# A change to a kernel

A Trainium2 kernel in raw Bass. Each change is traced through the code before it is run; then its result is given, and at the end why.

## The inputs

From the reference program:

~~~python
kernel_name = 'mk_cond_resid_d1_seqx_r4_d7d879'
_drawn_inputs = setup_inputs
def setup_inputs(seed: int=0):
    np.random.seed(seed)
    _w = jnp.asarray
    def _rec_inputs():
        import jax
        import jax.numpy as jnp
        _rk = jax.random.key(seed)
        x = -0.0005207 + 1.001 * jax.random.normal(jax.random.fold_in(_rk, 1), (16, 256, 256), jnp.float32)
        _lenS = 256 - jax.random.randint(jax.random.fold_in(_rk, 7), (16,), 0, max(1, 256 // 4) + 1, jnp.int32)
        _lenS2 = 256 - jax.random.randint(jax.random.fold_in(_rk, 8), (16,), 0, max(1, 256 // 4) + 1, jnp.int32)
        fside_Bx8_0 = jax.random.uniform(jax.random.fold_in(_rk, 11), (16, 8), jnp.float32, 0.0, 0.556406)
        condB_sharedgateprob = jax.random.uniform(jax.random.fold_in(_rk, 12), (16,), jnp.float32, 0.0, 0.794948)
        return (x, fside_Bx8_0, condB_sharedgateprob)
    x, fside_Bx8_0, condB_sharedgateprob = _rec_inputs()
    def _L0_cond_setup():
        import jax, jax.numpy as jnp
        import numpy as np
        E, B, S, D, F = (8, 2, 256, 256, 1024)
        key = jax.random.key(seed)
        ks = jax.random.split(key, 9)
        sc_d = 1.0 / np.sqrt(D)
        sc_f = 1.0 / np.sqrt(F)
        hidden_states = jax.random.normal(ks[0], (B, S, D), dtype=jnp.float32)
        gating_probs = jax.nn.softmax(jax.random.normal(ks[1], (B, E), dtype=jnp.float32), axis=-1)
        shared_gate_prob = jax.nn.sigmoid(jax.random.normal(ks[2], (B, 1), dtype=jnp.float32))
        Wg = jax.random.normal(ks[3], (E, D, F), dtype=jnp.float32) * sc_d
        Wu = jax.random.normal(ks[4], (E, D, F), dtype=jnp.float32) * sc_d
        Wd = jax.random.normal(ks[5], (E, F, D), dtype=jnp.float32) * sc_f
        Sg = jax.random.normal(ks[6], (D, F), dtype=jnp.float32) * sc_d
        Su = jax.random.normal(ks[7], (D, F), dtype=jnp.float32) * sc_d
        Sd = jax.random.normal(ks[8], (F, D), dtype=jnp.float32) * sc_f
        return {'hidden_states': hidden_states, 'gating_probs': gating_probs, 'shared_gate_prob': shared_gate_prob, 'Wg': Wg, 'Wu': Wu, 'Wd': Wd, 'Sg': Sg, 'Su': Su, 'Sd': Sd}
    _L0_cond_all = _L0_cond_setup()
    _L0_cond_in = {k: v for k, v in _L0_cond_all.items() if k in ('Wg', 'Wu', 'Wd', 'Sg', 'Su', 'Sd')}
    del _L0_cond_all
    return {'x': x, 'fside_Bx8_0': fside_Bx8_0, 'condB_sharedgateprob': condB_sharedgateprob, 'L0_cond_Wg': _L0_cond_in['Wg'], 'L0_cond_Wu': _L0_cond_in['Wu'], 'L0_cond_Wd': _L0_cond_in['Wd'], 'L0_cond_Sg': _L0_cond_in['Sg'], 'L0_cond_Su': _L0_cond_in['Su'], 'L0_cond_Sd': _L0_cond_in['Sd']}
def setup_inputs(seed=0):
    import zlib
    import numpy as np
    out = dict(_drawn_inputs(seed))
    spreads = {}
    factors = {}
    for name, (base, spread) in spreads.items():
        noise = np.random.default_rng([zlib.crc32(name.encode()), seed]).standard_normal(out[name].shape)
        drawn = base * np.exp(spread * noise) if base else spread * noise
        out[name] = jnp.asarray(drawn.astype(out[name].dtype))
    for name, factor in factors.items():
        out[name] = (out[name] * factor).astype(out[name].dtype)
    return out
~~~

## The kernel

This version passes the check below. Parts that the changes do not touch are left out, as marked.

~~~python
from contextlib import ExitStack
import concourse.bass as bass
from concourse import mybir
F32 = mybir.dt.float32
F32R = mybir.dt.float32r
ALU = mybir.AluOpType
ACT = mybir.ActivationFunctionType
P = 128
TOKENS = 512
P = 128
TOKENS = 512
SLOTS = 4
AHEAD = 2
D0, D1, A11, A12, S3, A22, S1, S2, S4 = range(9)
A21 = S3
FORMS = 9
RAW_BLOCKS = 4
GATE_FORMS = 7
DA11, DA12, DA22, DS1, DS2, DS3, DS4 = range(7)
B11, T1, B21, T2, B22, T3, T4 = range(7)
X_FORMS = 7
X_SUM_AT = {2: T1, 4: T2, 6: T3, 8: T4}
X_HI_AT = {6: B11, 8: T1, 10: B21, 12: T2, 14: B22, 16: T3, 18: T4}
X_LO_AT = {10: B11, 12: T1, 14: B21, 16: T2, 18: B22, 20: T3, 22: T4}
X_EXPERTS = 3
U3_EXPERT = 3
OPENING_EXPERTS = 4
OPENING_DELAY = 8
HI_IN_UNIT = {7: 9}
HI_BEHIND_UNIT = {1: 3, 2: 4, 3: 5, 4: 6, 5: 7, 6: 8}
DOWN_HI_IN_UNIT = {2: 0, 5: 2, 6: 3, 7: 4}
DOWN_HI_BEHIND_UNIT = {3: 1}
FIRST_X_HI = (B11, T1, B21, B22, T2, T3, T4)
SUM_OF = {T1: 0, T2: 1, T3: 2, T4: 3}
H_AT = {B11: 0, T1: 2, B22: 4, B21: 6, T2: 8, T3: 10, T4: 12}
def moe_kernel(nc, xT, w, probs, shared_gate, out):
    TILES, _, DC, _ = xT.shape
    EXPERTS, CHUNKS, _, W_COLS = w.shape
    BATCH, ROUTED = probs.shape
    HALVES = BATCH // TILES
    SEQ = TOKENS // HALVES
    GROUPS = TILES // 2
    PER = EXPERTS * CHUNKS
    PAIRS = CHUNKS // 2
    PER_PAIRS = EXPERTS * PAIRS
    LAST = GROUPS * PER - 1
    LAST_PAIR = (GROUPS - 1) * PER_PAIRS - 1
    BLOCK_COLS = RAW_BLOCKS * P
    G_COLS = GATE_FORMS * P
    W_SLOT = FORMS * P
    assert EXPERTS == ROUTED + 1 and W_COLS == BLOCK_COLS + DC * P and DC == 2 and TILES % 2 == 0
    assert CHUNKS == 8 and SLOTS == 4 and HALVES * TILES == BATCH
    kept_gate = nc.dram_tensor("kept_gate", [EXPERTS, CHUNKS, P, 2, G_COLS], F32, kind="Internal").ap()
    kept_down = nc.dram_tensor("kept_down", [EXPERTS, PAIRS, P, 2, G_COLS], F32, kind="Internal").ap()
    with ExitStack() as ctx:
        def sb(name, shape, dt=F32):
            return ctx.enter_context(nc.sbuf_tensor(name, shape, dt))
        def sem(name):
            return ctx.enter_context(nc.semaphore(name))
        acc = sb("acc", [P, TILES, DC, TOKENS])
# ... lines 61 to 66 left out
        with ExitStack() as opening_only:
            def early(name, shape, dt=F32):
                return opening_only.enter_context(nc.sbuf_tensor(name, shape, dt))
# ... lines 70 to 84 left out
        def gate_forms(s):
            return sb(f"gate_forms{s}", [P, pair_cols], F32R)
# ... lines 87 to 113 left out
        def w_cols(t, s, first, last):
            return t[:, s, first * P : (last + 1) * P]
        def raw_of(s, first, last):
            return w_cols(w_raw, s, first, last)
        def hi_of(s, first, last):
            return w_cols(w_hi, s, first, last)
        def lo_of(s, first, last):
            return w_cols(w_lo, s, first, last)
        chain_ps = ctx.enter_context(nc.psum_tensor("chain_ps", [P, 2, TOKENS], F32))
        side_ps = ctx.enter_context(nc.psum_tensor("side_ps", [P, TOKENS], F32))
        p53_ps = ctx.enter_context(nc.psum_tensor("p53_ps", [P, TOKENS], F32))
        down_ps = ctx.enter_context(nc.psum_tensor("down_ps", [P, 2, DC, TOKENS], F32))
        q2_ps, q4_ps = down_ps[:, 0, 0, :], down_ps[:, 0, 1, :]
# ... lines 127 to 137 left out
        stored = sem("stored")
# ... lines 139 to 160 left out
        q_done = {q: sem(f"q{q}_done") for q in range(1, 8)}
# ... lines 162 to 169 left out
        h_summed = {f: sem(f"h_sum{f}") for f in (T1, T2, T3, T4)}
# ... lines 171 to 179 left out
        finished = {q: sem(f"q{q}_finished") for q in (2, 3, 4, 5)}
# ... lines 181 to 186 left out
        block = ctx.enter_context(nc.Block())
        def after(engine, signal, count):
            if not isinstance(count, int) or count > 0:
                engine.wait_ge(signal, count)
        def group(g, e, k):
            return g * PER + e * CHUNKS + k
        def pair(g, e, j):
            return (g - 1) * PER_PAIRS + e * PAIRS + j
        def pair_before(g, e, j):
            if j > 0:
                return g, e, j - 1
            if isinstance(e, int) and e == 0:
                return g - 1, EXPERTS - 1, PAIRS - 1
            return g, e - 1, PAIRS - 1
        def is_first(e, j):
            return isinstance(e, int) and e == 0 and j == 0
        USE = 4 * 16
        SUMS_ALL = 2 * 16 * PER_PAIRS // 2
        def kept_all(s):
            return USE * PER // SLOTS + (2 * 16 if s == (CHUNKS - 2) % SLOTS else 0)
        @block.sync
        def _(sp):
            def of(a, e, k):
                if isinstance(e, int):
                    return a[e, k]
                return a[bass.ds(e, 1), k].rearrange("a p c -> (a p) c")
            def kept_of(a, e, k, part, first, last):
                c = slice(first * P, (last + 1) * P)
                if isinstance(e, int):
                    return a[e, k, :, part, c]
                return a[bass.ds(e, 1), k, :, part, c].rearrange("a p c -> (a p) c")
            def both_of(a, e, k):
                if isinstance(e, int):
                    return a[e, k].rearrange("p h c -> p (h c)")
                return a[bass.ds(e, 1), k].rearrange("a p h c -> (a p) (h c)")
            def load_blocks(e, k):
                s = k % SLOTS
                sp.dma_start(raw_of(s, A11, A22), of(w, e, k)[:, 0:BLOCK_COLS]).then_inc(w_loaded[s], 16)
            def load_down(e, k):
                s = k % SLOTS
                sp.dma_start(raw_of(s, D0, D1), of(w, e, k)[:, BLOCK_COLS:]).then_inc(d_loaded[s], 16)
            def load_x(t, c):
                sp.dma_start(acc[:, t, c, :], xT[t, :, c, :]).then_inc(x_loaded[t][c], 16)
            def keep(e, k):
                n = group(0, e, k)
# ... lines 232 to 234 left out
                if k % 2 == 1:
                    sp.wait_ge(d_lo_done, e * PAIRS + j + 1)
                elif isinstance(n, int) and n == 0:
                    sp.wait_ge(w0_lo_done, 4)
# ... lines 239 to 258 left out
            def fetch_gate(e, k):
                s = k % SLOTS
                sp.dma_start(gate_slot[s][:].bitcast(F32), both_of(kept_gate, e, k)).then_inc(gate_loaded[s], 16)
            def fetch_down(e, j):
                sp.dma_start(down_slot[j % 2][:].bitcast(F32), both_of(kept_down, e, j)).then_inc(down_loaded[j % 2], 16)
            def fetch(g, e, k):
                sp.wait_ge(p4_done, group(g, e, k) - 3)
                fetch_gate(e, k)
                if k % 2 == 1:
                    sp.wait_ge(q_done[3], pair(g, e, k // 2) - 1)
                    fetch_down(e, k // 2)
            def first_fetches():
# ... lines 271 to 286 left out
            def store(g):
                for t in range(2):
                    if g == 0:
                        sp.wait_ge(added[t], 1)
                    else:
                        sp.wait_ge(u3_added, 2 * g)
                        for number in (2, 3) if t == 0 else (4, 5):
                            sp.wait_ge(finished[number], g)
                    sp.dma_start(out[2 * g + t], acc[:, 2 * g + t]).then_inc(stored, 16)
            def store_block(t, c, signal, count):
                sp.wait_ge(signal, count)
                tile = 2 * (GROUPS - 1) + t
                sp.dma_start(out[tile, :, c, :], acc[:, tile, c, :]).then_inc(stored, 16)
            load_x(0, 0)
            load_blocks(0, 0)
            load_x(1, 0)
            load_x(0, 1)
            load_x(1, 1)
            load_blocks(0, 1)
            load_down(0, 0)
            load_down(0, 1)
            sp.dma_start(shared_sb[:], shared_gate.partition_broadcast(P)).then_inc(shared_loaded, 16)
# ... lines 309 to 312 left out
            for t in range(2, TILES):
                sp.dma_start(acc[:, t], xT[t]).then_inc(pair_loaded[t // 2 - 1], 16)
            for k in range(CHUNKS):
                keep(0, k)
# ... lines 317 to 332 left out
            first_fetches()
            for g in range(1, GROUPS):
                for k in range(SLOTS if g == 1 else 0, CHUNKS):
                    fetch(g, 0, k)
                with sp.Fori(1, U3_EXPERT + 1) as e:
                    for k in range(CHUNKS):
                        fetch(g, e, k)
                store(g - 1)
                with sp.Fori(U3_EXPERT + 1, EXPERTS) as e:
                    for k in range(CHUNKS):
                        fetch(g, e, k)
            store_block(1, 0, finished[3], GROUPS - 1)
            store_block(1, 1, side_added, 1)
            store_block(0, 0, finished[2], GROUPS - 1)
            store_block(0, 1, finished[4], GROUPS - 1)
            sp.wait_ge(stored, 16 * (TILES + 2))
        @block.gpsimd
        def _(pool):
            def subtract(dst, a, b):
                return nc.gpsimd.tensor_tensor(dst, a, b, ALU.subtract)
            def weight_sums(n, s):
                def step(dst, a, b, op):
                    nc.gpsimd.tensor_tensor(raw_of(s, dst, dst), raw_of(s, a, a), raw_of(s, b, b), op).then_inc(w_sums, 1)
                step(S1, A21, A22, ALU.add)
                step(S3, A11, A21, ALU.subtract)
                pool.wait_ge(w_sums, 4 * n - 3)
                step(S2, S1, A11, ALU.subtract)
                pool.wait_ge(w_sums, 4 * n - 1)
                step(S4, A12, S2, ALU.subtract)
            def down_sums(m, j):
                a, b = (2 * j) % SLOTS, (2 * j + 1) % SLOTS
                s1, s2, s3, s4 = (d_raw[:, j % 2, i * P : (i + 1) * P] for i in range(4))
                nc.gpsimd.tensor_tensor(s1, raw_of(a, D1, D1), raw_of(b, D1, D1), ALU.add).then_inc(d_sums, 1)
                subtract(s3, raw_of(a, D0, D0), raw_of(a, D1, D1)).then_inc(d_sums, 1)
                pool.wait_ge(d_sums, 4 * m + 1)
                subtract(s2, s1, raw_of(a, D0, D0)).then_inc(d_sums, 1)
                pool.wait_ge(d_sums, 4 * m + 3)
                subtract(s4, raw_of(b, D0, D0), s2).then_inc(d_sums, 1)
            def weight_lo(e, k):
                n, s = group(0, e, k), k % SLOTS
                pool.wait_ge(w_hi_done, 2 * n)
                if not isinstance(n, int) or n >= SLOTS:
                    pool.wait_ge(kept_stored[s], USE * (e * (CHUNKS // SLOTS) + k // SLOTS))
                subtract(lo_of(s, D0, S4), raw_of(s, D0, S4), hi_of(s, D0, S4).bitcast(F32)).then_inc(w_lo_done, 1)
            def down_lo(e, j):
                m = e * PAIRS + j
                pool.wait_ge(d_hi_done, m + 1)
                if not isinstance(m, int) or m >= 2:
                    pool.wait_ge(sums_stored[j % 2], 2 * 16 * (e * (PAIRS // 2) + j // 2))
                subtract(d_lo[:, j % 2], d_raw[:, j % 2], d_hi[:, j % 2].bitcast(F32)).then_inc(d_lo_done, 1)
            def x_source(g, form):
                if form in SUM_OF:
                    return x_sum[:, SUM_OF[form]]
                t, c = {B11: (0, 0), B21: (0, 1), B22: (1, 1)}[form]
                return acc[:, 2 * g + t, c, :]
# ... lines 388 to 401 left out
            def x_form_lo(g, form):
                pool.wait_ge(x_hi_done, X_FORMS * g + form + 1)
                subtract(x_lo[:, g % 2, form], x_source(g, form), x_hi[:, g % 2, form].bitcast(F32)).then_inc(x_lo_done, 1)
            def next_x(g, e, k, delay=0):
                at = e * CHUNKS + k - delay
                if g + 1 < GROUPS and at in X_SUM_AT:
                    x_form(g + 1, X_SUM_AT[at])
                if g + 1 < GROUPS and at in X_LO_AT:
                    x_form_lo(g + 1, X_LO_AT[at])
            def next_sums(e, k):
                n = group(0, e, k)
                s = (k + 1) % SLOTS
                if not isinstance(n, int) or n < PER - 1:
                    uses = e * (CHUNKS // SLOTS) + (k + 1) // SLOTS + 1
                    pool.wait_ge(w_loaded[s], 16 * uses)
                    weight_sums(n + 1, s)
            def pair_sums(e, k):
                n = group(0, e, k)
                uses = e * (CHUNKS // SLOTS) + k // SLOTS + 1
                pool.wait_ge(d_loaded[k % SLOTS], 16 * uses)
                pool.wait_ge(d_loaded[(k + 1) % SLOTS], 16 * uses)
                if not isinstance(n, int) or n >= 4:
                    pool.wait_ge(d_hi_done, e * PAIRS + k // 2 - 1)
                down_sums(e * PAIRS + k // 2, k // 2)
            def prepare(e, k):
# ... lines 427 to 434 left out
            def part_lo(s, first, last):
                return subtract(lo_of(s, first, last), raw_of(s, first, last), hi_of(s, first, last).bitcast(F32))
# ... lines 437 to 448 left out
            def first_chunks():
# ... lines 450 to 479 left out
                down_lo(0, 3)
            def form_lo_of(form, q, count):
                pool.wait_ge(form_hi[form], count)
                subtract(h_forms[:, H_AT[form] + 1], h_full[form][:], h_forms[:, H_AT[form]].bitcast(F32)).then_inc(
                    form_lo[form], 1
                )
            def h_pair(g, e, j):
                n, pc = group(g, e, 2 * j), pair(g, e, j)
                static = isinstance(e, int) and e < X_EXPERTS
                started = not isinstance(pc, int) or pc > 0
                if started:
                    pool.wait_ge(h1_done, n)
                    pool.wait_ge(h_summed[T1], pc)
                    if isinstance(pc, int) and pc == 1:
                        pool.wait_ge(down_done[0], PER)
                        pool.wait_ge(kept_stored[2], kept_all(2))
                        pool.wait_ge(kept_stored[3], kept_all(3))
                    subtract(h_t2[:], h_b1[:], h_t1[:]).then_inc(h_summed[T2], 1)
                    pool.wait_ge(h0_done, n)
                    pool.wait_ge(h_summed[T2], pc)
                    subtract(h_t4[:], h_b0[:], h_t2[:]).then_inc(h_summed[T4], 1)
                    subtract(h_t3[:], h_b1[:], h_a1[:]).then_inc(h_summed[T3], 1)
                    form_lo_of(T2, 6, pc)
                    form_lo_of(T4, 4, pc)
                    if static:
                        next_x(g, e, 2 * j)
                    form_lo_of(T3, 7, pc)
                elif static:
                    next_x(g, e, 2 * j)
                pool.wait_ge(h1_done, n + 1)
                pool.wait_ge(h0_done, n + 1)
                if isinstance(pc, int) and pc == 0:
                    pool.wait_ge(down_done[0], PER - 2)
                    pool.wait_ge(kept_stored[0], kept_all(0))
                    pool.wait_ge(kept_stored[1], kept_all(1))
                subtract(h_t1[:], h_a1[:], h_a0[:]).then_inc(h_summed[T1], 1)
                if static:
                    next_x(g, e, 2 * j + 1)
                form_lo_of(T1, 5, pc + 1)
            def add_u3(g, t):
                pool.wait_ge(tapped[7], g * PER_PAIRS)
                pool.wait_ge(finished[5 if t else 4], g)
                a = acc[:, 2 * g + t, 1, :]
                nc.gpsimd.tensor_tensor(a, u3_sum[:, g % 2], a, ALU.add).then_inc(u3_added, 1)
            first_chunks()
            for e in range(1, OPENING_EXPERTS):
                for k in range(CHUNKS):
                    prepare(e, k)
            with pool.Fori(OPENING_EXPERTS, EXPERTS - 1) as e:
                for k in range(CHUNKS):
                    prepare(e, k)
            for k in range(CHUNKS):
                prepare(EXPERTS - 1, k)
            for g in range(1, GROUPS):
                for e in range(X_EXPERTS):
                    for j in range(PAIRS):
                        h_pair(g, e, j)
                for j in range(PAIRS):
                    h_pair(g, U3_EXPERT, j)
                    if g > 1 and j < 2:
                        add_u3(g - 1, j)
                with pool.Fori(U3_EXPERT + 1, EXPERTS) as e:
                    for j in range(PAIRS):
                        h_pair(g, e, j)
            pool.wait_ge(tapped[7], LAST_PAIR)
            for t in range(2):
                a = acc[:, 2 * (GROUPS - 1) + t, 1, :]
                nc.gpsimd.tensor_tensor(a, u3_sum[:, (GROUPS - 1) % 2], a, ALU.add).then_inc(u3_added, 1)
        @block.tensor
        def _(pe):
            def product(bank, weights, moving, start, stop, goes_on=False):
                (w_high, w_low), (hi, lo) = weights, moving
                on = dict(skip_group_check=goes_on)
                nc.tensor.matmul(bank, w_high, hi, start=start, stop=False, **on)
                nc.tensor.matmul(bank, w_high, lo, start=False, stop=False, **on)
                return nc.tensor.matmul(bank, w_low, hi, start=False, stop=stop, **on)
            def made(s, form):
                return hi_of(s, form, form), lo_of(s, form, form)
            def two(slot, form):
                return slot[:, form * P : (form + 1) * P], slot[:, G_COLS + form * P : G_COLS + (form + 1) * P]
            def fetched(s, form):
                return two(gate_slot[s], form - A11)
            def x_of(g, form, first):
                if first:
                    pe.wait_ge(x_lo_done, X_FORMS * g + form + 1)
                return x_hi[:, g % 2, form, :], x_lo[:, g % 2, form, :]
            def p4(g, k, n, first=False):
                pe.wait_ge(up1_done, n + 1)
                weights = made(k % SLOTS, A22) if g == 0 else fetched(k % SLOTS, A22)
                product(chain_ps[:, k % 2, :], weights, x_of(g, T4, first), start=False, stop=True, goes_on=True).then_inc(
                    p4_done, 1
                )
            def first_w(part):
                pe.wait_ge(w0_lo_done, part + 1)
            def down0(k, start, stop, parts=range(DC)):
                for c in parts:
                    last = product(
                        down_ps[:, 0, c, :], made(k % SLOTS, D0 + c), (h0_hi[:, k % 2], h0_lo[:, k % 2]), start, stop
                    )
                if c == DC - 1:
                    last.then_inc(down_done[0], 1)
            def down1(k, start, stop, parts=range(DC)):
                for c in parts:
                    last = product(down_ps[:, 1, c, :], made(k % SLOTS, D0 + c), (h1_hi[:], h1_lo[:]), start, stop)
                if c == DC - 1:
                    last.then_inc(down_done[1], 1)
            def p1_of(n, k):
# ... lines 587 to 594 left out
                after(pe, h_lo_done[0], n - 1)
                product(chain_ps[:, k % 2, :], made(s, A11), x_of(0, B11, opening), start=True, stop=True).then_inc(p1_done, 1)
            def p5_of(n, k):
                opening = isinstance(n, int) and n == 0
                after(pe, gate1_done, n)
                if opening:
                    first_w(1)
                elif isinstance(n, int) and n == 1:
                    pe.wait_ge(w_lo_done, 1)
                product(p53_ps[:], made(k % SLOTS, S1), x_of(0, T1, opening), start=True, stop=True).then_inc(p5_done, 1)
            def p6_of(n, k):
                pe.wait_ge(p1_tapped, n + 1)
                opening = isinstance(n, int) and n == 0
                product(
                    chain_ps[:, k % 2, :], made(k % SLOTS, S2), x_of(0, T2, opening), start=False, stop=True, goes_on=True
                ).then_inc(p6_done, 1)
            def p2_of(n, k):
                after(pe, h_lo_done[1], n)
                opening = isinstance(n, int) and n == 0
                product(side_ps[:], made(k % SLOTS, A12), x_of(0, B21, opening), start=True, stop=True).then_inc(p2_done, 1)
            def p3_of(n, k):
                pe.wait_ge(p5_tapped, n + 1)
                opening = isinstance(n, int) and n == 0
                product(
                    p53_ps[:], made(k % SLOTS, S4), x_of(0, B22, opening), start=False, stop=True, goes_on=True
                ).then_inc(p3_done, 1)
            def p7_of(n, k):
                pe.wait_ge(u2_tapped, n + 1)
                opening = isinstance(n, int) and n == 0
                if opening:
                    first_w(2)
                product(
                    chain_ps[:, k % 2, :], made(k % SLOTS, S3), x_of(0, T3, opening), start=False, stop=True, goes_on=True
                ).then_inc(p7_done, 1)
# ... lines 629 to 660 left out
            Q_OF = {1: (DA11, B11), 2: (DA12, B21), 3: (DS4, B22), 4: (DA22, T4), 5: (DS1, T1), 6: (DS2, T2), 7: (DS3, T3)}
            SUM_BANK = {2: q2_ps, 3: q3_ps, 4: q4_ps, 5: q5_ps}
            def q(number, g, e, j, pc):
# ... lines 664 to 675 left out
                if number in SUM_BANK:
# ... lines 677 to 679 left out
                    elif start:
                        pe.wait_ge(finished[number], g - 1)
                    ins = product(SUM_BANK[number], weights, moving, start=start, stop=True, goes_on=not start)
                else:
                    ins = product(side_ps[:], weights, moving, start=number == 1, stop=True, goes_on=number != 1)
                ins.then_inc(q_done[number], 1)
            def last_down():
                slot = down_slot[(PAIRS - 1) % 2]
                d11, d12, d22 = two(slot, DA11), two(slot, DA12), two(slot, DA22)
                d21 = last_d21[:, 0], last_d21[:, 1]
                def of_form(form):
                    pe.wait_ge(form_lo[form], LAST_PAIR + 1)
                    return h_forms[:, H_AT[form]], h_forms[:, H_AT[form] + 1]
                pe.wait_ge(down_loaded[(PAIRS - 1) % 2], 16 * (GROUPS - 1) * PER_PAIRS // 2)
                pe.wait_ge(kept_stored[(CHUNKS - 2) % SLOTS], kept_all((CHUNKS - 2) % SLOTS))
                h_a0_form = of_form(B11)
                product(q2_ps, d11, h_a0_form, start=False, stop=True, goes_on=True)
                product(q4_ps, d21, h_a0_form, start=False, stop=True, goes_on=True)
                h_a1_form = of_form(T2)
                product(q3_ps, d11, h_a1_form, start=False, stop=True, goes_on=True)
                pe.wait_ge(tapped[7], LAST_PAIR)
                product(side_ps[:], d21, h_a1_form, start=True, stop=True)
                h_b1_form = of_form(B22)
                product(q3_ps, d12, h_b1_form, start=False, stop=True, goes_on=True).then_inc(q_done[3], 1)
                product(side_ps[:], d22, h_b1_form, start=False, stop=True, goes_on=True).then_inc(side_done, 1)
                h_b0_form = of_form(B21)
                product(q2_ps, d12, h_b0_form, start=False, stop=True, goes_on=True).then_inc(q_done[2], 1)
                product(q4_ps, d22, h_b0_form, start=False, stop=True, goes_on=True).then_inc(q_done[4], 1)
            def two_groups(g, e, j):
                na, pc = group(g, e, 2 * j), pair(g, e, j)
                nb = na + 1
                first = is_first(e, j)
                opening = first and g == 1
                before = pair_before(g, e, j)
                def down_step(number, tile, k, c):
                    if not opening:
                        q(number, *before, pc - 1)
                    elif tile == 0:
                        if c == 0:
                            pe.wait_ge(h_lo_done[0], PER - CHUNKS + k + 1)
# ... lines 720 to 734 left out
                def p5(n, k):
                    if opening and k == 0:
                        pe.wait_ge(gate1_done, n)
                    else:
                        pe.wait_ge(h1_done, n)
                    product(
                        p53_ps[:], fetched(k % SLOTS, S1), x_of(g, T1, first and k == 0), start=True, stop=True
                    ).then_inc(p5_done, 1)
                def p6(n, k):
                    pe.wait_ge(p1_seeded, n - PER + 1)
                    product(
                        chain_ps[:, k % 2, :], fetched(k % SLOTS, S2), x_of(g, T2, first and k == 0), start=False, stop=True, goes_on=True
                    ).then_inc(p6_done, 1)
                def p2(k):
                    product(
                        chain_ps[:, 1 - k % 2, :], fetched(k % SLOTS, A12), x_of(g, B21, first and k == 0), start=False, stop=True, goes_on=True
                    ).then_inc(p2_done, 1)
                def p7(n, k):
                    pe.wait_ge(u4_done, n - PER + 1)
                    product(
                        chain_ps[:, k % 2, :], fetched(k % SLOTS, S3), x_of(g, T3, first and k == 0), start=False, stop=True, goes_on=True
                    ).then_inc(p7_done, 1)
                def p3(k):
                    product(
                        p53_ps[:], fetched(k % SLOTS, S4), x_of(g, B22, first and k == 0), start=False, stop=True, goes_on=True
                    ).then_inc(p3_done, 1)
# ... lines 761 to 800 left out
        def _(act):
# ... lines 802 to 810 left out
            def down_hi(e, j):
                m = e * PAIRS + j
                act.wait_ge(d_sums, 4 * (m + 1))
                if not isinstance(m, int) or m >= 2:
                    act.wait_ge(sums_stored[j % 2], 2 * 16 * (e * (PAIRS // 2) + j // 2))
                nc.scalar.copy(d_hi[:, j % 2], d_raw[:, j % 2]).then_inc(d_hi_done, 1)
            def ahead_of(e, k):
                return (e, k + AHEAD) if k + AHEAD < CHUNKS else (e + 1, k + AHEAD - CHUNKS)
# ... lines 819 to 832 left out
            def next_x(g, e, k, delay=0):
                at = e * CHUNKS + k - delay
                if g + 1 < GROUPS and isinstance(e, int) and at in X_HI_AT:
                    x_form_hi(g + 1, X_HI_AT[at])
            def h1_hi_of(n):
                act.wait_ge(h1_done, n + 1)
                after(act, down_done[1], n)
                nc.scalar.copy(h1_hi[:], side_ps[:]).then_inc(h_hi_done[1], 1)
            def h0_hi_of(n, k):
                act.wait_ge(h0_done, n + 1)
                after(act, down_done[0], n - 1)
                nc.scalar.copy(h0_hi[:, k % 2], chain_ps[:, k % 2, :]).then_inc(h_hi_done[0], 1)
            def tap5(n):
                act.wait_ge(p5_done, n + 1)
                after(act, up1_done, n)
                nc.scalar.copy(tap_p5[:], p53_ps[:]).then_inc(p5_tapped, 1)
            def tap1(n, k):
                act.wait_ge(p1_done, n + 1)
                after(act, gate0_done, n)
                nc.scalar.copy(tap_p1[:], chain_ps[:, k % 2, :]).then_inc(p1_tapped, 1)
            def tap_u2_of(n, k):
                act.wait_ge(p6_done, n + 1)
                after(act, gate1_done, n)
                nc.scalar.copy(tap_u2[:], chain_ps[:, k % 2, :]).then_inc(u2_tapped, 1)
            def silu_of(t, n):
                act.wait_ge((gate0_done, gate1_done)[t], n + 1)
                after(act, (h0_done, h1_done)[t], n)
                nc.scalar.activation(silu[:, t], gate[:, t], ACT.Silu).then_inc(silu_done[t], 1)
            def both_hi(n):
                weight_hi(n // CHUNKS, n % CHUNKS, 0)
                weight_hi(n // CHUNKS, n % CHUNKS, 1)
            def unit(e, k):
# ... lines 865 to 893 left out
                if down_behind is not None:
                    down_hi(0, down_behind)
            def form_hi_of(form, number, ready, count, pc, full=None):
                act.wait_ge(ready, count)
                after(act, q_done[number], pc)
                nc.scalar.copy(h_forms[:, H_AT[form]], h_full[form][:] if full is None else full).then_inc(form_hi[form], 1)
            def silu1(n):
                act.wait_ge(p3_done, n + 1)
                nc.scalar.activation(p53_ps[:], p53_ps[:], ACT.Silu).then_inc(silu_done[1], 1)
            def two_groups(g, e, j):
                na, pc = group(g, e, 2 * j), pair(g, e, j)
                nb = na + 1
                opening = is_first(e, j) and g == 1
                def seed(n, k):
                    act.wait_ge(p1_done, n + 1)
                    if opening and k == 0:
                        act.wait_ge(h_lo_done[0], n)
                    else:
                        act.wait_ge(h0_done, n)
                    nc.scalar.copy(chain_ps[:, 1 - k % 2, :], chain_ps[:, k % 2, :]).then_inc(p1_seeded, 1)
                def silu0(n, k):
                    act.wait_ge(p2_done, n + 1)
                    act.wait_ge(h0_done, n)
                    nc.scalar.activation(silu[:, 0], chain_ps[:, 1 - k % 2, :], ACT.Silu).then_inc(silu_done[0], 1)
                if opening:
                    h1_hi_of(na - 1)
                    h0_hi_of(na - 1, CHUNKS - 1)
                else:
                    silu1(na - 1)
                    if isinstance(pc, int) and pc == 1:
                        act.wait_ge(down_done[0], PER)
                        act.wait_ge(down_done[1], PER)
                    form_hi_of(B22, 3, h1_done, na, pc - 1)
                seed(na, 2 * j)
                tap5(na)
                if not opening:
                    form_hi_of(T2, 6, h_summed[T2], pc, pc - 1)
                    form_hi_of(T4, 4, h_summed[T4], pc, pc - 1)
                silu0(na, 2 * j)
                if not opening:
                    form_hi_of(T3, 7, h_summed[T3], pc, pc - 1)
                next_x(g, e, 2 * j)
                silu1(na)
                seed(nb, 2 * j + 1)
                tap5(nb)
                if not opening:
                    form_hi_of(B21, 2, h0_done, na, pc - 1)
                silu0(nb, 2 * j + 1)
                next_x(g, e, 2 * j + 1)
                form_hi_of(B11, 1, h0_done, nb, pc)
                form_hi_of(T1, 5, h_summed[T1], pc + 1, pc)
            act.wait_ge(warm_set, 1)
            nc.scalar.activation(warm[:], warm[:], ACT.Silu).then_inc(warmed, 1)
            def first_w_hi(first, last):
                nc.scalar.copy(hi_of(0, first, last), raw_of(0, first, last)).then_inc(w0_hi_done, 1)
            def second_w_hi(first, last, signal):
                nc.scalar.copy(hi_of(1, first, last), raw_of(1, first, last)).then_inc(signal, 1)
            def first_unit():
                x_form_hi(0, B11)
                act.wait_ge(w_loaded[0], 16)
# ... lines 954 to 991 left out
            for e in range(1, OPENING_EXPERTS):
                for k in range(CHUNKS):
                    unit(e, k)
            with act.Fori(OPENING_EXPERTS, EXPERTS - 1) as e:
                for k in range(CHUNKS):
                    unit(e, k)
            for k in range(CHUNKS):
                unit(EXPERTS - 1, k)
            for g in range(1, GROUPS):
                for e in range(X_EXPERTS):
                    for j in range(PAIRS):
                        two_groups(g, e, j)
                with act.Fori(X_EXPERTS, EXPERTS) as e:
                    for j in range(PAIRS):
                        two_groups(g, e, j)
            count = LAST_PAIR + 1
            form_hi_of(T2, 6, h1_done, LAST, LAST_PAIR, full=h_a1[:])
            silu1(LAST)
            form_hi_of(B22, 3, h1_done, LAST + 1, LAST_PAIR, full=p53_ps[:])
            form_hi_of(B21, 2, h0_done, LAST + 1, LAST_PAIR, full=chain_ps[:, 1, :])
        @block.vector
        def _(dve):
            def coef_of(g, e, t, half):
                c = e * BATCH + (2 * g + t) * HALVES + half
                return coef[:, c : c + 1] if isinstance(c, int) else coef[:, bass.ds(c, 1)]
            def half_of(half):
                return slice(half * SEQ, (half + 1) * SEQ)
            def weighed(dst, a, b, g, e, t, signal):
                for half in range(HALVES):
                    s = half_of(half)
                    ins = nc.vector.scalar_tensor_tensor(
                        dst[:, s], a[:, s], coef_of(g, e, t, half), b[:, s], ALU.mult, ALU.mult
                    )
                ins.then_inc(signal, 1)
            def plus(dst, a, b):
                return nc.vector.tensor_tensor(dst, a, b, ALU.add)
            def minus(dst, a, b):
                return nc.vector.tensor_tensor(dst, a, b, ALU.subtract)
            def h0(g, e, k, n, dst=None):
                dve.wait_ge(p4_done, n + 1)
                dve.wait_ge(silu_done[0], n + 1)
                bank = chain_ps[:, k % 2, :]
                weighed(bank if dst is None else dst, silu[:, 0], bank, g, e, 0, h0_done)
            def h1_made(e, n):
                dve.wait_ge(silu_done[1], n + 1)
                dve.wait_ge(up1_done, n + 1)
                weighed(side_ps[:], silu[:, 1], side_ps[:], 0, e, 1, h1_done)
            def h1(g, e, n, dst):
                dve.wait_ge(silu_done[1], n + 1)
                dve.wait_ge(up1_done, n + 1)
                weighed(dst, silu[:, 1], p53_ps[:], g, e, 1, h1_done)
            def h0_lo_of(n, k):
                dve.wait_ge(h_hi_done[0], n + 1)
                after(dve, down_done[0], n - 1)
                minus(h0_lo[:, k % 2], chain_ps[:, k % 2, :], h0_hi[:, k % 2].bitcast(F32)).then_inc(h_lo_done[0], 1)
            def h1_lo_of(n):
                dve.wait_ge(h_hi_done[1], n + 1)
                after(dve, down_done[1], n)
                minus(h1_lo[:], side_ps[:], h1_hi[:].bitcast(F32)).then_inc(h_lo_done[1], 1)
            def gate0(n):
                dve.wait_ge(p2_done, n + 1)
                dve.wait_ge(p1_tapped, n + 1)
                after(dve, silu_done[0], n)
                plus(gate[:, 0], tap_p1[:], side_ps[:]).then_inc(gate0_done, 1)
            def gate1(n):
                dve.wait_ge(p3_done, n + 1)
                dve.wait_ge(u2_tapped, n + 1)
                after(dve, silu_done[1], n)
                plus(gate[:, 1], tap_u2[:], p53_ps[:]).then_inc(gate1_done, 1)
            def up1_made(n, k):
                dve.wait_ge(p7_done, n + 1)
                dve.wait_ge(p5_tapped, n + 1)
                dve.wait_ge(gate0_done, n + 1)
                plus(side_ps[:], tap_p5[:], chain_ps[:, k % 2, :]).then_inc(up1_done, 1)
            def add(t):
                dve.wait_ge(down_done[t], PER)
                a = acc[:, t]
                plus(a, down_ps[:, t], a).then_inc(added[t], 1)
            def unit(e, k):
                n = group(0, e, k)
# ... lines 1072 to 1078 left out
            def u4(n, k):
                dve.wait_ge(p6_done, n + 1)
                dve.wait_ge(p5_tapped, n + 1)
                plus(p53_ps[:], tap_p5[:], chain_ps[:, k % 2, :]).then_inc(u4_done, 1)
            def up1(n, k):
                dve.wait_ge(p7_done, n + 1)
                plus(silu[:, 1], tap_p5[:], chain_ps[:, k % 2, :]).then_inc(up1_done, 1)
            def form_lo_of(form, count, full=None):
                dve.wait_ge(form_hi[form], count)
                full = h_full[form][:] if full is None else full
                minus(h_forms[:, H_AT[form] + 1], full, h_forms[:, H_AT[form]].bitcast(F32)).then_inc(form_lo[form], 1)
            def tap(number, g, pc, first):
                dve.wait_ge(q_done[number], pc + 1)
                if number == 7 and first:
                    after(dve, u3_added, 2 * (g - 2))
                    ins = nc.vector.tensor_copy(u3_sum[:, g % 2], side_ps[:])
                else:
                    into = {1: acc[:, 2 * g, 0, :], 6: acc[:, 2 * g + 1, 0, :], 7: u3_sum[:, g % 2]}[number]
                    ins = plus(into, side_ps[:], into)
                ins.then_inc(tapped[number], 1)
            def finish_q(number, g, into):
                dve.wait_ge(q_done[number], g * PER_PAIRS)
                if number == 2:
                    dve.wait_ge(tapped[1], g * PER_PAIRS)
                elif number == 5:
                    dve.wait_ge(tapped[6], g * PER_PAIRS)
                elif number == 3:
                    dve.wait_ge(finished[5], g)
                bank = {2: q2_ps, 3: q3_ps, 4: q4_ps, 5: q5_ps}[number]
                for dst in into:
                    ins = plus(dst, bank, dst)
                ins.then_inc(finished[number], 1)
            def two_groups(g, e, j):
                na, pc = group(g, e, 2 * j), pair(g, e, j)
                nb = na + 1
                ka, kb = 2 * j, 2 * j + 1
                first = is_first(e, j)
                second = isinstance(e, int) and e == 0 and j == 1
                opening = first and g == 1
                gp, ep, jp = pair_before(g, e, j)
                if opening:
                    h1_lo_of(na - 1)
                    h0(0, EXPERTS - 1, CHUNKS - 1, na - 1)
                    h0_lo_of(na - 1, CHUNKS - 1)
                else:
                    form_lo_of(B11, pc)
                    up1(na - 1, ka - 1)
                    if isinstance(pc, int) and pc == 1:
                        for s in range(2):
                            dve.wait_ge(sums_stored[s], SUMS_ALL)
                    h1(gp, ep, na - 1, h_b1[:])
                    h0(gp, ep, ka - 1, na - 1, h_b0[:])
                    form_lo_of(B22, pc)
                u4(na, ka)
                if not opening:
                    tap(1, gp, pc - 1, False)
                if second and g == 1:
                    add(0)
                elif second:
                    finish_q(4, g - 1, [acc[:, 2 * (g - 1), 1, :]])
                up1(na, ka)
                if opening:
                    dve.wait_ge(w_lo_done, PER - 1)
                    dve.wait_ge(d_lo_done, PER_PAIRS)
                else:
                    dve.wait_ge(h_summed[T3], pc)
                h1(g, e, na, h_a1[:])
                h0(g, e, ka, na, h_a0[:])
                if not opening:
                    tap(6, gp, pc - 1, False)
                if opening:
                    add(1)
                if first and g > 1:
                    finish_q(5, gp, [acc[:, 2 * gp + 1, c, :] for c in range(DC)])
                u4(nb, kb)
                if not opening:
                    form_lo_of(B21, pc)
                    tap(7, gp, pc - 1, is_first(ep, jp))
                if second and g > 1:
                    finish_q(2, g - 1, [acc[:, 2 * (g - 1), 0, :]])
                    finish_q(3, g - 1, [acc[:, 2 * (g - 1) + 1, 0, :]])
            def first_forms():
                x = [[acc[:, t, c, :] for t in range(2)] for c in range(DC)]
                sums = [down_ps[:, i // 2, i % 2, :] for i in range(4)]
                full = {B11: x[0][0], T1: sums[0], B21: x[1][0], T2: sums[1], B22: x[1][1], T3: sums[2], T4: sums[3]}
                def x_lo_of(form):
                    dve.wait_ge(x_hi_done, FIRST_X_HI.index(form) + 1)
                    minus(x_lo[:, 0, form], full[form], x_hi[:, 0, form].bitcast(F32)).then_inc(x_lo_done, 1)
                def w_lo_of(first, last, parts):
                    dve.wait_ge(w0_hi_done, parts)
                    minus(lo_of(0, first, last), raw_of(0, first, last), hi_of(0, first, last).bitcast(F32)).then_inc(
                        w0_lo_done, 1
                    )
                def w_sum(dst, a, b, op):
                    nc.vector.tensor_tensor(raw_of(0, dst, dst), raw_of(0, a, a), raw_of(0, b, b), op).then_inc(w0_sums, 1)
                def x_sum_of(i, a, b):
                    minus(sums[i], a, b).then_inc(x_sums, 1)
                x_lo_of(B11)
                w_lo_of(A11, A12, 1)
                w_sum(S1, A21, A22, ALU.add)
                w_sum(S3, A11, A21, ALU.subtract)
                dve.wait_ge(w0_sums, 1)
                w_sum(S2, S1, A11, ALU.subtract)
                dve.wait_ge(w0_sums, 3)
                w_sum(S4, A12, S2, ALU.subtract)
                dve.wait_ge(x_loaded[0][0], 16)
                dve.wait_ge(x_loaded[1][0], 16)
                x_sum_of(0, x[0][1], x[0][0])
                w_lo_of(S1, S4, 2)
                x_lo_of(T1)
                x_lo_of(B21)
                dve.wait_ge(x_loaded[1][1], 16)
                dve.wait_ge(x_sums, 1)
                x_sum_of(1, x[1][1], sums[0])
                dve.wait_ge(x_loaded[0][1], 16)
                x_sum_of(2, x[1][1], x[0][1])
                x_lo_of(T2)
                x_lo_of(B22)
                dve.wait_ge(x_sums, 2)
                x_sum_of(3, x[1][0], sums[1])
                w_lo_of(S3, A22, 3)
                x_lo_of(T3)
                gate0(0)
                gate1(0)
                x_lo_of(T4)
                up1_made(0, 0)
            def first_steps():
                dve.wait_ge(coef_steps, 3)
                h1_made(0, 0)
                h0(0, 0, 0, 0)
                h1_lo_of(0)
                dve.wait_ge(w0_hi_done, 4)
                minus(lo_of(0, D0, D1), raw_of(0, D0, D1), hi_of(0, D0, D1).bitcast(F32)).then_inc(w0_lo_done, 1)
                gate1(1)
                gate0(1)
                up1_made(1, 1)
                h0_lo_of(0, 0)
                h1_made(0, 1)
            def last_pair():
# ... lines 1218 to 1230 left out
                form_lo_of(B21, count, full=up0)
                dve.wait_ge(q_done[5], LAST_PAIR)
                dve.wait_ge(tapped[6], LAST_PAIR)
                dve.wait_ge(u3_added, 2 * g)
                for c in range(DC):
                    plus(a[1][c], q5_ps, a[1][c]).then_inc(finished[5], 1)
                dve.wait_ge(q_done[3], count)
                dve.wait_ge(finished[5], g)
                plus(a[1][0], q3_ps, a[1][0]).then_inc(finished[3], 1)
                dve.wait_ge(side_done, 1)
                dve.wait_ge(finished[5], g + 1)
                plus(a[1][1], side_ps[:], a[1][1]).then_inc(side_added, 1)
                dve.wait_ge(q_done[2], count)
                dve.wait_ge(tapped[1], LAST_PAIR)
                plus(a[0][0], q2_ps, a[0][0]).then_inc(finished[2], 1)
                dve.wait_ge(q_done[4], count)
                plus(a[0][1], q4_ps, a[0][1]).then_inc(finished[4], 1)
            nc.vector.memset(warm[:], 0.0).then_inc(warm_set, 1)
            first_forms()
            first_steps()
            for k in range(2, CHUNKS):
                unit(0, k)
            with dve.Fori(1, EXPERTS) as e:
                for k in range(CHUNKS):
                    unit(e, k)
            for g in range(1, GROUPS):
                for j in range(PAIRS):
                    two_groups(g, 0, j)
                with dve.Fori(1, EXPERTS) as e:
                    for j in range(PAIRS):
                        two_groups(g, e, j)
            last_pair()
def kernel(x, fside_Bx8_0, condB_sharedgateprob, L0_cond_Wg, L0_cond_Wu, L0_cond_Wd, L0_cond_Sg, L0_cond_Su, L0_cond_Sd):
# ... lines 1264 to 1270 left out
    def up(a):
        return a.reshape(-1, dc, P, chunks, P).transpose(0, 3, 2, 1, 4).reshape(-1, chunks, P, d)
    def down(a):
        return a.reshape(-1, chunks, P, d)
# ... lines 1275 to 1287 left out
    args = [nc.dram_tensor(n, a.shape, mybir.dt.from_np(a.dtype), kind="ExternalInput").ap() for n, a in arrays.items()]
    out = nc.dram_tensor("outT", xT.shape, F32, kind="ExternalOutput").ap()
# ... lines 1290 to 1294 left out
~~~

## The check

Each version is built for the chip and then run in the instruction-level simulator with its race detector on. The run must end, and the outputs must be finite and agree with the reference within bounds. A version can fail by a data race, a semaphore race, a deadlock, NaN or inf, wrong values, a read of memory that it has not written, or a refusal by the build. The simulator fills memory that was never written with NaN and refuses most reads of bytes that still belong to an earlier tile. The race detector takes semaphore waits and drains, with what follows from them, as order. Queue order serves between TensorE's matmuls and transposes, except in the row-tile case below; on another engine it does not order a compute instruction's write after an earlier compute instruction's read, whatever the distance. It also counts as data races, when nothing orders them, two engines on one PSUM bank and 32-partition quadrant, reads included; two matmuls from different row tiles of one tiling mode into one bank and quadrant; and two Pool instructions in which different Q7 cores both read or both write the same 16 partitions, the cores being counted from each operand's start partition. A wait on an engine's compute instruction covers its earlier compute instructions. Most reads of SBUF or PSUM bytes last written under another tensor's name are refused, padding included.

## Change 1, to the kernel above

~~~diff
--- before.py
+++ after.py
@@ -198,6 +198,10 @@
             if isinstance(e, int) and e == 0:
                 return g - 1, EXPERTS - 1, PAIRS - 1
             return g, e - 1, PAIRS - 1
+        def is_last(g, e, j):
+            return g == GROUPS - 1 and isinstance(e, int) and e == EXPERTS - 1 and j == PAIRS - 1
+        def half_cols(half):
+            return slice(half * TOKENS // 2, (half + 1) * TOKENS // 2)
         def is_first(e, j):
             return isinstance(e, int) and e == 0 and j == 0
         USE = 4 * 16
@@ -293,10 +297,10 @@
                         for number in (2, 3) if t == 0 else (4, 5):
                             sp.wait_ge(finished[number], g)
                     sp.dma_start(out[2 * g + t], acc[:, 2 * g + t]).then_inc(stored, 16)
-            def store_block(t, c, signal, count):
+            def store_block(t, c, signal, count, cols=slice(0, TOKENS)):
                 sp.wait_ge(signal, count)
                 tile = 2 * (GROUPS - 1) + t
-                sp.dma_start(out[tile, :, c, :], acc[:, tile, c, :]).then_inc(stored, 16)
+                sp.dma_start(out[tile, :, c, cols], acc[:, tile, c, cols]).then_inc(stored, 16)
             load_x(0, 0)
             load_blocks(0, 0)
             load_x(1, 0)
@@ -344,8 +348,9 @@
             store_block(1, 0, finished[3], GROUPS - 1)
             store_block(1, 1, side_added, 1)
             store_block(0, 0, finished[2], GROUPS - 1)
-            store_block(0, 1, finished[4], GROUPS - 1)
-            sp.wait_ge(stored, 16 * (TILES + 2))
+            for half in range(2):
+                store_block(0, 1, finished[4], GROUPS - 1 + half, half_cols(half))
+            sp.wait_ge(stored, 16 * (TILES + 3))
         @block.gpsimd
         def _(pool):
             def subtract(dst, a, b):
@@ -512,6 +517,8 @@
                     pool.wait_ge(down_done[0], PER - 2)
                     pool.wait_ge(kept_stored[0], kept_all(0))
                     pool.wait_ge(kept_stored[1], kept_all(1))
+                if is_last(g, e, j):
+                    return
                 subtract(h_t1[:], h_a1[:], h_a0[:]).then_inc(h_summed[T1], 1)
                 if static:
                     next_x(g, e, 2 * j + 1)
@@ -538,9 +545,11 @@
                     h_pair(g, U3_EXPERT, j)
                     if g > 1 and j < 2:
                         add_u3(g - 1, j)
-                with pool.Fori(U3_EXPERT + 1, EXPERTS) as e:
+                with pool.Fori(U3_EXPERT + 1, EXPERTS - 1) as e:
                     for j in range(PAIRS):
                         h_pair(g, e, j)
+                for j in range(PAIRS):
+                    h_pair(g, EXPERTS - 1, j)
             pool.wait_ge(tapped[7], LAST_PAIR)
             for t in range(2):
                 a = acc[:, 2 * (GROUPS - 1) + t, 1, :]
@@ -941,7 +950,8 @@
                 silu0(nb, 2 * j + 1)
                 next_x(g, e, 2 * j + 1)
                 form_hi_of(B11, 1, h0_done, nb, pc)
-                form_hi_of(T1, 5, h_summed[T1], pc + 1, pc)
+                if not is_last(g, e, j):
+                    form_hi_of(T1, 5, h_summed[T1], pc + 1, pc)
             act.wait_ge(warm_set, 1)
             nc.scalar.activation(warm[:], warm[:], ACT.Silu).then_inc(warmed, 1)
             def first_w_hi(first, last):
@@ -1001,9 +1011,11 @@
                 for e in range(X_EXPERTS):
                     for j in range(PAIRS):
                         two_groups(g, e, j)
-                with act.Fori(X_EXPERTS, EXPERTS) as e:
+                with act.Fori(X_EXPERTS, EXPERTS - 1) as e:
                     for j in range(PAIRS):
                         two_groups(g, e, j)
+                for j in range(PAIRS):
+                    two_groups(g, EXPERTS - 1, j)
             count = LAST_PAIR + 1
             form_hi_of(T2, 6, h1_done, LAST, LAST_PAIR, full=h_a1[:])
             silu1(LAST)
@@ -1150,13 +1162,13 @@
                     add(1)
                 if first and g > 1:
                     finish_q(5, gp, [acc[:, 2 * gp + 1, c, :] for c in range(DC)])
+                if second and g > 1:
+                    finish_q(2, g - 1, [acc[:, 2 * (g - 1), 0, :]])
+                    finish_q(3, g - 1, [acc[:, 2 * (g - 1) + 1, 0, :]])
                 u4(nb, kb)
                 if not opening:
                     form_lo_of(B21, pc)
                     tap(7, gp, pc - 1, is_first(ep, jp))
-                if second and g > 1:
-                    finish_q(2, g - 1, [acc[:, 2 * (g - 1), 0, :]])
-                    finish_q(3, g - 1, [acc[:, 2 * (g - 1) + 1, 0, :]])
             def first_forms():
                 x = [[acc[:, t, c, :] for t in range(2)] for c in range(DC)]
                 sums = [down_ps[:, i // 2, i % 2, :] for i in range(4)]
@@ -1244,7 +1256,9 @@
                 dve.wait_ge(tapped[1], LAST_PAIR)
                 plus(a[0][0], q2_ps, a[0][0]).then_inc(finished[2], 1)
                 dve.wait_ge(q_done[4], count)
-                plus(a[0][1], q4_ps, a[0][1]).then_inc(finished[4], 1)
+                for half in range(2):
+                    cols = half_cols(half)
+                    plus(a[0][1][:, cols], q4_ps[:, cols], a[0][1][:, cols]).then_inc(finished[4], 1)
             nc.vector.memset(warm[:], 0.0).then_inc(warm_set, 1)
             first_forms()
             first_steps()
~~~

### Trace

1. The hunks in order:
   - New helpers `is_last` and `half_cols`.
   - `store_block` gains `cols`. The final store of (0, 1) becomes two, on `finished[4]`, and the final `stored` wait becomes `16 * (TILES + 3)`.
   - Pool `h_pair` returns before the `h_t1` subtraction and its lo form on the last pair, and the last expert leaves the Pool `Fori`.
   - Act skips `form_hi_of(T1, ...)` on the last pair, and the last expert leaves the Act `Fori`.
   - Vector `finish_q(2)` and `finish_q(3)` move above `u4(nb, kb)` and `tap(7)`.
   - The last `finished[4]` add is split in two halves.

2. Sizes. x is (16, 256, 256), so BATCH is 16. With TOKENS 512 and SEQ 256, HALVES is 2, TILES 8 and GROUPS 4. EXPERTS is 9, PER 72, PER_PAIRS 36, LAST 287 and LAST_PAIR 3*36-1 = 107. `half_cols` gives 0:256 and 256:512.

3. Does `is_last` misfire with a loop register? `isinstance(e, int)` guards the comparison, and `g == GROUPS - 1` is a Python test. In a `Fori` it is False. It is True only for g=3, e=8, j=3, where pc = 2*36 + 8*4 + 3 = 107. That call now exists on both Pool and Act because expert 8 is a Python call.

4. Do the split loops cover the same trips? Pool ran 4..8, and now runs 4..7 and then 8. Act ran 3..8, and now runs 3..7 and then 8. With integer e=8, the Pool's `static` is 8 < 3, so False. Act `next_x` has at = 64 to 71, and `X_HI_AT` ends at 22, so nothing is emitted. The `pc == 1` branches need g=1, e=0. The wait values are the same numbers, now constants.

5. Who needs form T1 of pair 107? `Q_OF[5]` uses T1, and `q(number, *before, pc - 1)` runs for pairs up to 106. `last_down` takes forms B11, T2, B22 and B21 only. The next reader of `h_t1` would be the following `h_pair`, which does not exist. `h_summed[T1]` ends at 107, and its last printed wait is `pool.wait_ge(h_summed[T1], pc)` with 107. `form_hi[T1]` and `form_lo[T1]` end at 107, and q 5 of pair 106 needs 107. Lines 1218 to 1230 of `last_pair` are left out. A wait there for 108 would hang, but none is printed.

6. Did the removed Act wait on `h_summed[T1]` >= 108 carry another order? The following Act copy is T2 from `h_a1`. It waits `h1_done` >= 287, which is `h1(g, e, na)` with na = 286, the write of `h_a1`. It overwrites `h_forms[:, 8]` after `q_done[6]` >= 107. The Pool's read of that block for the lo form precedes `form_lo[T2]` = 107. The body of `q` is partly left out, but q 6 consumes that lo form, so the order runs through it rather than through T1. The B22 and B21 copies rest on `h1_done` and `h0_done` >= 288 and on `q_done[3]` and `q_done[2]` >= 107. `silu1(LAST)` has its own `p3_done` wait. Nothing printed leaned on T1.

7. With T1 gone the Pool reaches its final adds sooner. Can they run early? `pool.wait_ge(tapped[7], LAST_PAIR)` still requires 107 taps into `u3_sum[:, 1]`. The last of these is `tap(7, gp, 106, ...)` in the vector's last pair. The adds touch `acc[:, 6 + t, 1, :]`. Earlier readers of those blocks made the group-3 x forms, and the lo forms wait on `x_hi_done`. Later vector adds follow `dve.wait_ge(u3_added, 2 * g)`: two add_u3 calls in each of groups 2 and 3 plus two final adds give 6, matching g=3, although the line that sets g is left out.

8. The moved `finish_q` calls, at g=2, j=1, where pc = 37. `finish_q(2, 1, ...)` waits `q_done[2]` >= 36 and `tapped[1]` >= 36. The `tap(1)` of the j=0 call raised `tapped[1]` to 36. The `q_done[2]` increment comes from q 2 of pair 35, issued by the tensor engine in its j=0 call. It needs B21's lo form, which the vector engine makes at the end of its j=0 call. That is earlier in the vector program.
   `finish_q(3, 1, ...)` waits `q_done[3]` >= 36 and `finished[5]` >= 1. The latter was given by `finish_q(5)` at j=0. At g=3 the values are 72, 72 and 2, given in the same way. The order inside the tensor call is left out (761 to 800), but `before` ties each call to its own preceding pair, so no printed line makes these waits depend on u4, B21 or tap 7 of the j=1 call.

9. Does the tensor engine overwrite a bank while it is read? A start product into q2 or q3 for the new group waits `finished[number]` >= g - 1, so 1 at g=2. That product is held until the moved add completes, and the add now comes sooner, which only releases it sooner. Destinations are `acc[:, 2, 0]` and `acc[:, 3, 0]`. The j=1 taps write `acc[:, 4, 0]`, `acc[:, 5, 0]` and `u3_sum[:, 0]`, which are disjoint. The earlier writes of `acc[:, 3, 0]` through tap 6 and finish 5 are covered by `finished[5]`.

10. Can `u4(nb)` now be starved in a cycle? The tensor engine waits for `u4_done` at p7 of nb. The vector engine first waits for q 2 and q 3 of pair 35, which precede the whole j=1 tensor call. Their inputs come from Act and vector steps of the j=0 call. No edge returns to the delayed u4. `tap(7, 2, 36, True)` waits for `u3_added` >= 0, hence not at all, and at g=3 for 2, produced during group 2.

11. The split final add. `finished[4]` is incremented by `finish_q(4)` at g=2 and g=3, then now twice: 1, 2, 3, 4. The stores wait 3 and 4, both raised by the vector engine. Other waits on it ask at most 2 from the Pool or `store`, and `finished[4]` start waits ask at most 2. At value 3, columns 0:256 are complete while the vector engine writes 256:512. The DMA reads only `acc[:, 6, 1, 0:256]`, so there is no overlap. Both adds read `q4_ps` after `q_done[4]` >= 108, the final product. Their fp32 element alignment and PSUM use, with one PSUM input each, agree with the Trainium skill's page on PSUM.

12. `stored`: `store(0..2)` gives 6 DMAs, then 3 + 2 blocks, so 11 * 16 = 176. The final wait is 16 * (8 + 3) = 176. The full sum is needed, so completion order among the DMAs is immaterial. Source and destination slices are both [128, 256].

13. Weighing. Every printed edge closes. The riskiest new access is the DMA of `acc[:, 6, 1, 0:256]` beside the second half's add, closed by disjoint columns and `store_block(0, 1, finished[4], GROUPS - 1 + half, half_cols(half))`. The residual risk is an unseen dependence of `last_pair` on the dropped T1 form, or the tensor order of the q products. The forecast is a pass.

Verdict before the run: it passes the check (chance of passing: 88 in 100).

### Result

The version passed the check. It also gave the right result on a Trainium2 chip.

## Why change 1 passed

A near version failed with a data race:

~~~text
PsumBankConflict: PSUM bank conflict (core 0): DVE READ(down_ps) and the earlier PE WRITE(down_ps) both use PSUM bank 5, partitions 0-31, and nothing orders them: the earlier instruction is PE instruction #9186 and engine DVE is only synchronized with PE instructions through #9183.
Prior Instruction I-6678 :  PE Matmult out=[dt.float32@down_ps_set+768:[[2048, 128], [1, 256]]] in=[dt.float32r@h_forms_set+3328:[[7168, 128], [1, 256]], dt.float32r@down_forms1_set+1152:[[1792, 128], [1, 128]]] start_tensor_calc=False stop_tensor_calc=True tile_size=(128, 128) tile_position=(0, 0)  update:S[q4_done]++1
[cut]
~~~

From that version to this one:

~~~diff
--- before.py
+++ after.py
@@ -714,9 +714,5 @@
                 h_b0_form = of_form(B21)
                 product(q2_ps, d12, h_b0_form, start=False, stop=True, goes_on=True).then_inc(q_done[2], 1)
-                for half in range(2):
-                    cols = half_cols(half)
-                    product(
-                        q4_ps[:, cols], d22, [h[:, cols] for h in h_b0_form], start=False, stop=True, goes_on=True
-                    ).then_inc(q_done[4], 1)
+                product(q4_ps, d22, h_b0_form, start=False, stop=True, goes_on=True).then_inc(q_done[4], 1)
             def two_groups(g, e, j):
                 na, pc = group(g, e, 2 * j), pair(g, e, j)
@@ -1260,6 +1256,6 @@
                 dve.wait_ge(tapped[1], LAST_PAIR)
                 plus(a[0][0], q2_ps, a[0][0]).then_inc(finished[2], 1)
+                dve.wait_ge(q_done[4], count)
                 for half in range(2):
-                    dve.wait_ge(q_done[4], count + half)
                     cols = half_cols(half)
                     plus(a[0][1][:, cols], q4_ps[:, cols], a[0][1][:, cols]).then_inc(finished[4], 1)
~~~

The easiest place to break is the last drain of `q4_ps`. The vector add is split into two column halves, yet both halves lie in the same PSUM bank and partitions. What keeps it right is that the product stays whole, one `product(q4_ps, d22, h_b0_form, ...)` with one `q_done[4]` increment, and that `dve.wait_ge(q_done[4], count)` stands before both adds. The tensor engine has then finished with the bank before the vector engine reads it.

The near version split the product too and waited `count + half` inside the loop. The first add therefore read `q4_ps` while the second half's matmuls were still unsynchronised. Its message shows this: a PE write at `down_ps_set+768` of 256 columns, the second half of the block at 512, with `update:S[q4_done]++1`, against a DVE read of bank 5 synchronised only through #9183, three matmuls before #9186. Disjoint columns do not help. The check's text and the PSUM page both count a conflict by bank and 32-partition quadrant.

The split store is safe for another reason. It reads SBUF columns 0:256 of `acc` after the third `finished[4]` increment, while the vector engine writes 256:512, and PSUM is not involved.

The trace in hindsight. The forecast was right. Step 11 decided it: both halves read `q4_ps` after `q_done[4]` >= 108, with the final product whole; steps 11 and 12 recount correctly (stores at 3 and 4, `stored` 176). Step 13 ranks the SBUF store as riskiest; the near version's failure shows the PSUM drain was the closer edge.

The bound of 2 that step 11 gives for the other waits on `finished[4]` stands: `store(2)` asks 2, `add_u3` asks 1 and 2, and the start waits ask at most g - 1 = 2. Step 4 is false where it says that `X_HI_AT` ends at 22: it ends at 18, and 22 is the last key of `X_LO_AT`. Its conclusion stands, since 64 to 71 lie above both. Step 7 is false where it says that the wait requires 107 taps into `u3_sum[:, 1]`: the 107 are counted over all groups, and the 36 of group 2 go into `u3_sum[:, 0]`. The wait still covers the last tap into `u3_sum[:, 1]`.

Steps 6, 8 and 9 rested partly on the left-out bodies of `q` and the tensor `two_groups`, and step 5 on the left-out start of `last_pair`. The pass settles those doubts for the simulator, and the chip run gave the right result.

To carry over. When a final PSUM drain is split by columns to overlap its store, check that the last matmul into that bank and quadrant is awaited before the first half is read; disjoint columns protect the SBUF store but not the PSUM bank.
